# A change to a kernel

A Trainium2 kernel in Tile. Each change is traced through the code before it is run; then its result is given, and at the end why.

## The inputs

The reference program's inputs, by name, type and shape:

~~~text
x: float32 [8, 256, 512]
fside_S2_0: float32 [256]
ctx_2048: float32 [8, 256, 512]
mask_BxSx4224_bf0: bool [8, 256, 1056]
L0_attn_Wq: float32 [512, 512]
L0_attn_Wk: float32 [128, 512]
L0_attn_Wv: float32 [128, 512]
L0_attn_Wo: float32 [512, 512]
L0_attn_lambda_q1: float32 [16]
L0_attn_lambda_k1: float32 [16]
L0_attn_lambda_q2: float32 [16]
L0_attn_lambda_k2: float32 [16]
L0_attn_ln_w: float32 [32]
L0_xattn_k: float32 [32, 512]
L0_ffn_gate_up_proj: float32 [8, 704, 512]
L0_ffn_down_proj: float32 [8, 512, 352]
L0_ffn_router_w: float32 [8, 512]
L1_attn_w_qkv: float32 [1536, 512]
L1_attn_w_o: float32 [512, 512]
L1_xattn_wq: float32 [512, 512]
L1_xattn_wk: float32 [512, 512]
L1_xattn_wv: float32 [512, 512]
L1_xattn_wo: float32 [512, 512]
L1_ffn_W_gate: float32 [16, 512]
L1_ffn_W_qkv: float32 [1536, 512]
~~~

## The kernel

This version passes the check below. Parts that the changes do not touch are left out, as marked.

~~~python
# ... lines 1 to 4 stand in the diff
from concourse import mybir
from concourse._compat import with_exitstack
from concourse.masks import make_identity
F32 = mybir.dt.float32
BF16 = mybir.dt.bfloat16
AF = mybir.ActivationFunctionType
ALU = mybir.AluOpType
AX = mybir.AxisListType
PSUM = bass.MemoryType.PSUM
P = 128
B, S, D = 8, 256, 512
NT = B * S // P
TPG = 4
NG = NT // TPG
GT = TPG * P
KB = D // P
EPS = 1e-5
FAR = 1.0e30
H0, HD0 = 16, 16
LAMBDA_INIT = 0.8 - 0.6 * math.exp(-0.3 * 12)
H1, HD1 = 16, 32
NHEAD = 8
NH = S // NHEAD
E, FF = 8, 352
FCH = [(0, 128), (128, 128), (256, 96)]
KPAD = 128 + D
NB = 2 * B * S // P + E - 1
NS = 2 * B * S // P + E // 2
# ... lines 33 to 38 stand in the diff
    xin = a["x"].rearrange("b s d -> (b s) d").rearrange("(t p) d -> p t d", p=P)
    cin = a["ctx_2048"].rearrange("b s d -> (b s) d").rearrange("(t p) d -> p t d", p=P)
    xout = out.rearrange("b s d -> (b s) d").rearrange("(t p) d -> p t d", p=P)
    const = ctx.enter_context(tc.tile_pool(name="const", bufs=1))
    small = ctx.enter_context(tc.tile_pool(name="small", bufs=4))
    def x_tiles(pool):
        return [pool.tile([P, D], F32, tag=f"x{t}", name=f"x{t}") for t in range(NT)]
    rt = ctx.enter_context(tc.tile_pool(name="m_rt", bufs=1))
    x = []
    x_first = ExitStack()
    x.extend(x_tiles(x_first.enter_context(tc.tile_pool(name="xa", bufs=1))))
# ... lines 50 to 53 left out
    ident = const.tile([P, P], F32, tag="ident", name="ident")
    make_identity(nc, ident)
    ident_b = const.tile([P, P], BF16, tag="ident_b", name="ident_b")
    nc.vector.tensor_copy(ident_b, ident)
    pick = const.tile([P, 32], F32, tag="pick", name="pick")
    nc.vector.tensor_reduce(pick, ident.rearrange("p (s j) -> p j s", s=4), AX.X, ALU.add)
    ones_v = const.tile([P, 32], F32, tag="ones_v", name="ones_v")
    nc.gpsimd.memset(ones_v, 1.0)
    neg_half = const.tile([P, H1], F32, tag="neg_half", name="neg_half")
    nc.gpsimd.memset(neg_half, -0.5)
    dram = ctx.enter_context(tc.tile_pool(name="dram", bufs=1, space=bass.MemoryType.DRAM))
    filters = dram.tile([NH, P, KPAD], F32, tag="filters", name="filters")
    xd = dram.tile([NT, P, D], F32, tag="xd", name="xd")
# ... lines 67 to 72 stand in the diff
            nc.sync.dma_start(
                out=filters[h : h + n],
                in_=a["L0_xattn_k"][h : h + n].unsqueeze(1).broadcast_to([n, P, KPAD]),
            )
    def toeplitz(h):
        flat = filters[h].rearrange("m c -> (m c)")[KPAD - D :]
        return flat.rearrange("(m c) -> m c", c=KPAD - 1)[:, :D]
    flip = [0]
    def evacuate(dst, src):
# ... lines 82 to 86 left out
    def wait_for(ins, name, reason):
        tc.add_manual_dep(
# ... lines 89 to 91 left out
            reason=reason,
        )
    def load_w(slot, at, src, cols, behind=None):
        view = slot[:, at : at + KB * cols].rearrange("p (k c) -> p k c", k=KB)
        ins = nc.sync.dma_start(out=view, in_=src.rearrange("(k p) c -> p k c", p=P))
        if behind:
            wait_for(ins.ins, behind, "not among the tokens' transfers")
# ... lines 99 to 103 left out
    def moments(mv, src):
        st = small.tile([P, 6], F32, tag="bn_st", name="bn_st")
        nc.vector.bn_stats(out=st, in_=src)
        nc.vector.bn_aggr(out=mv, in_=st)
    def norm_later(dst, src, later=lambda f: f()):
# ... lines 109 to 117 left out
    def transpose(psum, dst, src, tag="tr"):
        pt = psum.tile([P, KB, P], F32, tag=tag, name="pt")
        for k in range(KB):
            nc.tensor.transpose(pt[:, k, :], src[:, k * P : (k + 1) * P], ident)
        evacuate(dst, pt)
    def project(ps, lhsT, rhs, n=KB):
        for k in range(n):
            nc.tensor.matmul(ps, lhsT=lhsT(k), rhs=rhs(k), start=(k == 0), stop=(k == n - 1))
    MM, TR = 0.86, 0.45
    def product_steps(tile, lhsT, rhs, done):
        ps = []
        def step(k):
            if k == 0:
                ps.append(tile())
            nc.tensor.matmul(
                ps[0], lhsT=lhsT(k), rhs=rhs(k), start=(k == 0), stop=(k == KB - 1)
            )
            if k == KB - 1:
                done(ps[0])
        return [(MM, lambda k=k: step(k)) for k in range(KB)]
    def turned(pools, dst, src, tag="mm"):
        pt = pools.tile([P, KB, P], F32, tag=tag, name="pt")
# ... lines 140 to 150 stand in the diff
        r = work.tile([P, D], F32, tag="row", name="res", bufs=3)
        nc.vector.tensor_tensor(r, ps, x[t], ALU.add)
        at(1, "mid", norm_later(x[t], r, lambda f: at(0, "end", f)))
    class Pipeline:
        def __init__(self):
            self.steps = []
        def push(self, *stages):
            self.steps.append(list(stages))
            for step in reversed(self.steps):
                step.pop(0)()
            self.steps = [step for step in self.steps if step]
# ... lines 162 to 166 left out
    def diff_attention():
# ... lines 168 to 170 left out
        wk = load_w(w, 2048, a["L0_attn_Wk"], P)
        wq_in = load_w(w, 0, a["L0_attn_Wq"], D)
        wv = load_w(w, 2560, a["L0_attn_Wv"], P)
        wo = w[:, 3072:5120].rearrange("p (k c) -> p k c", k=KB)
# ... lines 175 to 190 left out
        wq = w[:, 5120:7168].rearrange("p (k c) -> p k c", k=KB)
# ... lines 192 to 199 left out
        half = const.tile([P, 2], F32, tag="half", name="half")
# ... lines 201 to 223 left out
            qT = work.tile([P, KB, GT], F32, tag="qT", name="qT")
# ... lines 225 to 229 left out
                    ps.append(pools.tile([P, TPG, P], F32, tag="mm", name="ps_v"))
# ... lines 231 to 247 left out
                        lambda: pools.tile([P, GT], F32, tag="mm", name="ps_k"),
# ... lines 249 to 293 left out
                ps = pools.tile([P, 2, 4], F32, tag="mm", name="ps_ss")
# ... lines 295 to 303 left out
                at(0, "end", lambda: nc.gpsimd.tensor_tensor(rr, rr, neg_half[:, :8], ALU.pow))
# ... lines 305 to 307 left out
                pt = pools.tile([P, 2, P], F32, tag="mm", name="pt_rr")
# ... lines 309 to 322 left out
        last = []
# ... lines 324 to 336 left out
                ps = pools.tile([P, H0], F32, tag="mm", name="ps_ss")
# ... lines 338 to 344 left out
                    wide[i] = work.tile([P, H0, 32], F32, tag="wide", name="wide")
# ... lines 346 to 354 left out
                pt = pools.tile([P, KB, P], F32, tag="mm", name="pt_rr")
# ... lines 356 to 363 left out
                at(1, "fill", out_tile(work, pools, t0 + i, yT, at))
# ... lines 365 to 370 left out
    def long_conv(router, load_experts, xh, ch, ps_t, meanwhile):
        skip = a["fside_S2_0"]
        with ExitStack() as st:
            work = st.enter_context(
                tc.tile_pool(name="c_work", bufs=2, side="right", reuse_waits="tile")
            )
            psum = st.enter_context(tc.tile_pool(name="c_ps", bufs=6, space=PSUM))
# ... lines 378 to 383 left out
            def turn(t):
                transpose(ps_t, xh[t % 2][:, :, t // 2, :], x[t])
# ... lines 386 to 397 left out
                kv = work.tile([P, KB, B, NHEAD, NHEAD], F32, tag="kv", name="kv")
# ... lines 399 to 448 left out
    def first_max(pool, p, n, iota, val, onehot):
        m = p.shape[1]
        shape = [P, m, n]
        nc.vector.tensor_reduce(val, p, AX.X, ALU.max)
        c = pool.tile(shape, F32, tag="fm", name="fm")
        nc.vector.tensor_tensor(c, p, val.unsqueeze(2).broadcast_to(shape), ALU.is_equal)
        nc.vector.tensor_tensor(c, c, iota.unsqueeze(1).broadcast_to(shape), ALU.mult)
        at = pool.tile([P, m], F32, tag="fm_at", name="fm_at")
        nc.vector.tensor_reduce(at, c, AX.X, ALU.min)
        nc.vector.tensor_tensor(
            onehot,
            iota.unsqueeze(1).broadcast_to(shape),
            at.unsqueeze(2).broadcast_to(shape),
            ALU.is_equal,
        )
    def softmax_small(pool, p, n):
        m = p.shape[1]
        shape = [P, m, n]
        mx = pool.tile([P, m], F32, tag="sm_mx", name="sm_mx")
        nc.vector.tensor_reduce(mx, p, AX.X, ALU.max)
        nc.vector.tensor_tensor(p, p, mx.unsqueeze(2).broadcast_to(shape), ALU.subtract)
        nc.scalar.activation(p, p, AF.Exp)
        nc.vector.tensor_reduce(mx, p, AX.X, ALU.add)
        nc.vector.reciprocal(mx, mx)
        nc.vector.tensor_tensor(p, p, mx.unsqueeze(2).broadcast_to(shape), ALU.mult)
    def index_row(pool, n, name):
        r = pool.tile([P, n], F32, tag=name, name=name)
        nc.gpsimd.iota(
            r,
            pattern=[[1, n]],
            base=-n,
            channel_multiplier=0,
            allow_small_or_imprecise_dtypes=True,
        )
        return r
    def experts(rt):
        wide = ExitStack()
# ... lines 486 to 506 left out
        idx = index_row(rt, E, "idx_e")
        before = rt.tile([P, P], F32, tag="before", name="before")
        ones = rt.tile([P, P], F32, tag="ones_m", name="ones_m")
        base = rt.tile([P, E], F32, tag="base", name="base")
        taken = rt.tile([P, PH, E], F32, tag="taken", name="taken")
        v12 = rt.tile([P, 2, NT], F32, tag="v12", name="v12")
        slots = rt.tile([P, 2, NT], mybir.dt.int32, tag="slots", name="slots")
# ... lines 514 to 591 left out
                def choose():
                    norm(PH - 1)
                    lg = rt.tile(shape, F32, tag="lg", name="lg", bufs=2)
                    nc.vector.tensor_tensor(
                        lg,
                        mv[:, :, 0:1].broadcast_to(shape),
                        csum.unsqueeze(1).broadcast_to(shape),
                        ALU.mult,
                    )
                    nc.vector.tensor_tensor(lg, raw, lg, ALU.subtract)
                    nc.vector.tensor_tensor(
                        lg, lg, rstd.unsqueeze(2).broadcast_to(shape), ALU.mult
                    )
                    softmax_small(rt, lg, E)
                    first_max(rt, lg, E, idx, v1, o1)
                    nc.vector.scalar_tensor_tensor(lg, o1, -2.0, lg, ALU.mult, ALU.add)
                    first_max(rt, lg, E, idx, v2, o2)
                    nc.vector.tensor_tensor(o, o1, o2, ALU.add)
                    for i in range(1, PH):
                        nc.vector.tensor_tensor(
                            taken[:, i, :], taken[:, i - 1, :], o[:, i - 1, :], ALU.add
                        )
                def send():
                    ps = ps_t.tile(shape, F32, tag="tr", name="ps_pl")
                    nc.tensor.matmul(ps, lhsT=before, rhs=o, start=True, stop=False)
                    nc.tensor.matmul(ps, lhsT=ones, rhs=taken, start=False, stop=True)
                    place = rt.tile(shape, F32, tag="place", name="place", bufs=2)
                    nc.vector.tensor_tensor(
                        place, ps, base.unsqueeze(1).broadcast_to(shape), ALU.add
                    )
                    for j, oj in enumerate((o1, o2)):
                        nc.vector.tensor_tensor(oj, oj, place, ALU.mult)
                        sj = rt.tile([P, PH], F32, tag="sj", name="sj", bufs=2)
                        nc.vector.tensor_reduce(sj, oj, AX.X, ALU.add)
                        nc.vector.tensor_copy(slots[:, j, half:NT:2], sj)
                    why = "every token has its own slots"
                    for i, t in enumerate(tiles):
                        for j in range(2):
                            ins = nc.gpsimd.indirect_dma_start(
                                out=xs[:, :],
                                out_offset=bass.IndirectOffsetOnAxis(
                                    ap=slots[:, j, t : t + 1], axis=0
                                ),
                                in_=xn[i],
                                in_offset=None,
                            )
                            for group in ("dispatch0", "dispatch1"):
                                tc.declare_no_dep(ins.ins, group=group, reason=why)
                            tc.add_to_no_dep_group(f"dispatch{half}", ins.ins)
                            if half == 0:
                                sent.append(ins.ins.name)
# ... lines 643 to 700 left out
            ex = rt.tile([P, NB], F32, tag="ex", name="ex")[:, :count]
# ... lines 702 to 705 left out
            row = rt.tile([P, NB], F32, tag="row", name="row_b")[:, :count]
# ... lines 707 to 737 left out
        def blocks(ps_t, buffers, late_tokens, meanwhile):
            with ExitStack() as st:
                late = st.enter_context(tc.tile_pool(name="m_dn", bufs=1, side="right", reuse_waits="tile"))
                work = st.enter_context(tc.tile_pool(name="m_work", bufs=2, side="right", reuse_waits="tile"))
                psum = st.enter_context(tc.tile_pool(name="m_ps", bufs=2, space=PSUM))
                xb, behind = {}, []
                why = "made on the chip by a minimum with the last one"
                def load(b):
                    half = int(b >= NE)
                    n = b - half * NE
                    e = nc.values_load(
                        tables["ex", half][0:1, n : n + 1],
                        engines=(mybir.EngineType.PE,),
                        min_val=0,
                        max_val=E - 1,
                        skip_runtime_bounds_check_because=why,
                    )
                    row = nc.values_load(
                        tables["row", half][0:1, n : n + 1],
                        engines=(mybir.EngineType.SP,),
                        min_val=0,
                        max_val=E * ROWS - P,
                        skip_runtime_bounds_check_because=why,
                    )
                    to = buffers[b % len(buffers)]
                    ins = nc.sync.dma_start(out=to, in_=xs[bass.ds(row, P), :])
                    if half == 0:
                        tc.declare_no_dep(
                            ins.ins,
                            group="dispatch1",
                            reason="all slots of these blocks are of tokens of the first half",
                        )
                        for name in sent:
                            wait_for(ins.ins, name, "the tokens of the first half")
                    xb[b] = e, row, to
# ... lines 773 to 783 left out
                def turn(b):
                    xT[b] = work.tile([P, KB, P], F32, tag="xT", name="xT_b")
                    if b < NE:
                        turned(ps_t, xT[b], xb[b][2], "tr")
                    else:
                        transpose(ps_t, xT[b], xb[b][2])
# ... lines 790 to 873 left out
                count = nc.values_load(
                    tables["count"][0:1, 0:1],
                    min_val=0,
                    max_val=NB - NE,
                    skip_runtime_bounds_check_because="a count of blocks",
# ... lines 879 to 890 left out
        def combine(t, buffers):
# ... lines 892 to 894 left out
            def load():
                nc.sync.dma_start(out=x[t], in_=xd[t])
                for j in range(2):
                    nc.gpsimd.indirect_dma_start(
                        out=y[j],
                        out_offset=None,
                        in_=ys[:, :],
                        in_offset=bass.IndirectOffsetOnAxis(ap=slots[:, j, t : t + 1], axis=0),
                    )
            def add(later=lambda f: f()):
                for j in range(2):
                    nc.vector.scalar_tensor_tensor(
                        x[t], y[j], v12[:, j, t : t + 1], x[t], ALU.mult, ALU.add
# ... lines 908 to 914 stand in the diff
            mybir.EngineType.DVE,
            mybir.EngineType.Activation,
            mybir.EngineType.Pool,
        }
        with ExitStack() as st:
            work = st.enter_context(tc.tile_pool(name=f"{name}_work", bufs=2))
            ps_sc = st.enter_context(tc.tile_pool(name=f"{name}_sc", bufs=1, space=PSUM))
            ps_pv = st.enter_context(tc.tile_pool(name=f"{name}_pv", bufs=1, space=PSUM))
            pools = st.enter_context(tc.tile_pool(name=f"{name}_ps", bufs=3, space=PSUM))
            st.enter_context(tc.manual_schedule(engines=engines))
            neg, terms = [], []
            for i in range(2):
                neg.append(work.tile([P, 3, 4, upb], F32, tag=f"neg{i}", name="neg", bufs=1))
# ... lines 928 to 938 left out
            def maxima(u):
                g, b, c = unit(u)
                q, k, _ = groups[g]
                ps = ps_sc.tile([P, 4, D], F32, tag="sc", name="ps_q")
                block = ps[:, :, : 3 * P].rearrange("p s (j k) -> p s j k", j=3)
                for j, (i, keys) in enumerate(((0, 0), (1, 1), (1, 0))):
                    for s in range(4):
                        rows = slice(32 * s, 32 * s + 32)
# ... lines 947 to 953 left out
                d = work.tile([P, 3, 4, P], F32, tag="rows", name="rows", bufs=1 if name == "s" else 2)
# ... lines 955 to 979 left out
            def turn(n):
                ps = pools.tile([P, 2, P], F32, tag="mm", name="ps_n")
                for i in range(2):
                    for s in range(4):
                        nc.tensor.matmul(
                            ps[32 * s : 32 * s + 32, i, :],
                            lhsT=terms[n % 2][:, i, s, :],
                            rhs=ident_b,
                            start=True,
                            stop=True,
                        )
                negT[n] = work.tile([P, S], BF16, tag="negT", name="negT")
                nc.scalar.copy(negT[n], ps.rearrange("p i c -> p (i c)"))
# ... lines 993 to 995 left out
                ps = ps_sc.tile([P, 4, D], F32, tag="sc", name="ps_k")
# ... lines 997 to 1030 left out
            def products(u):
# ... lines 1032 to 1034 left out
                late = u >= units - upb
# ... lines 1036 to 1048 left out
                first = p[:, 0:3:2] if late else p[:, 0:4:3]
# ... lines 1050 to 1062 left out
                if gather:
                    gather(work, pools, at, yT[u // upb], u // upb, c, ps[:, 0, :], r)
                else:
                    nc.vector.tensor_tensor(yT[u // upb][:, c, :], ps[:, 0, :], r, ALU.mult)
            upg = 2 * upb
            units = upg * NG
            wait = upb + 1
            lag = wait + 1
            now = [0]
            events = {}
# ... lines 1073 to 1079 stand in the diff
                    events.setdefault((now[0] + slots, place), []).append(f)
            def happen(place):
                for f in events.pop((now[0], place), []):
                    f()
            def fill(budget):
                while budget > 0.3:
                    if not current:
                        if after and after[0][0] <= now[0]:
                            due[0] = units + 99
                            current.extend(after.pop(0)[1])
# ... lines 1090 to 1102 left out
            def need(slot):
# ... lines 1104 to 1169 left out
    def feature_block(pools, r, xT, w, at, c, scale=1.0):
        cs = slice(at + c * P, at + (c + 1) * P)
        return product_steps(
            lambda: pools.tile([P, GT], F32, tag="mm", name="ps_f"),
            lambda k: w[:, k, cs],
            lambda k: xT[0][:, k, :],
            lambda ps: nc.scalar.mul(r[:, c, :], ps, scale),
        )
    def token_block(pools, xT, w, at, ti, done):
        return product_steps(
            lambda: pools.tile([P, D], F32, tag="mm", name="ps_t"),
            lambda k: xT[0][:, k, ti * P : (ti + 1) * P],
            lambda k: w[:, k, at : at + D],
            done,
        )
    def out_block(pools, yT, i, w, done):
        return product_steps(
            lambda: pools.tile([P, D], F32, tag="mm", name="ps_o"),
# ... lines 1188 to 1195 left out
    def self_attention(wqkv, wo, arrive):
        for steps in zip(*[arrive(t) for t in range(TPG)]):
            for f in steps:
                f()
        def prepare(work, pools, g, at, here):
            qT = work.tile([P, KB, GT], F32, tag="qT", name="qT")
# ... lines 1202 to 1207 left out
            if g + 1 < NG:
                for ti in range(TPG):
                    load, add, norm = arrive((g + 1) * TPG + ti)
                    first = max(0, 2 * KB * g - 1 + ti)
# ... lines 1212 to 1214 left out
            for ti in range(TPG):
                need.append(
                    (
                        5 + ti // 2 * (4 if g == NG - 1 else 2),
                        token_block(
                            pools, xT, wqkv, 2 * D, ti,
                            lambda ps, ti=ti: nc.scalar.copy(v[:, ti, :], ps),
# ... lines 1222 to 1241 left out
    def quadrants(m):
        return [[m[:, 2 * j : 2 * j + 2, i * S : (i + 1) * S] for j in range(2)] for i in range(2)]
    def seven_weights(work, w, eng):
        (a11, a12), (a21, a22) = quadrants(w)
        sums = [work.tile([P, 2, S], F32, tag="ws", name="ws", bufs=9) for _ in range(3)]
        eng.tensor_tensor(sums[0], a21, a22, ALU.add)
        eng.tensor_tensor(sums[1], sums[0], a11, ALU.subtract)
        eng.tensor_tensor(sums[2], a12, sums[1], ALU.subtract)
        eng.tensor_tensor(a21, a11, a21, ALU.subtract)
# ... lines 1251 to 1262 stand in the diff
            rows, cols = (tokens, weights) if token_major else (weights, tokens)
            for i in range(2):
                project(
                    ps[:, i, :],
                    lambda k: rows[n][:, k, i * P : (i + 1) * P],
                    lambda k: cols[n][:, k, :],
                    n=2,
                )
# ... lines 1271 to 1288 stand in the diff
            sc, sm = [], []
            def scores():
                for i in range(2):
                    ps = ps_s.tile([P, 2 * S], F32, tag="sc", name="ps_x")
                    q = lambda k: qT[:, k, q0 + i * P : q0 + (i + 1) * P]
                    project(ps[:, :S], q, lambda k: ctxT[:, k, :])
                    project(ps[:, S:], q, lambda k: kT[:, k, q0 : q0 + S])
                    mx = small.tile([P, 1], F32, tag="xmx", name="xmx")
                    nc.vector.tensor_reduce(mx, ps, AX.X, ALU.max, negate=True)
                    nc.vector.tensor_scalar(mx, mx, scale, None, ALU.mult)
                    sc.append(work.tile([P, 2 * S], F32, tag="sc", name="sc_x"))
                    sm.append(small.tile([P, 1], F32, tag="xsm", name="xsm"))
                    nc.scalar.activation(sc[i], ps, AF.Exp, bias=mx, scale=scale, accum_out=sm[i])
                    nc.vector.reciprocal(sm[i], sm[i])
            def products():
# ... lines 1304 to 1306 left out
                yT.append(work.tile([P, KB, S], F32, tag="yT", name="yT_x", bufs=1))
                for f in range(0, KB, 2):
                    po = pools.tile([P, 2, S], F32, tag="pv", name="po_x", bufs=2)
                    for i in range(2):
                        cols = slice((f + i) * P, (f + i + 1) * P)
                        project(
# ... lines 1313 to 1315 left out
                        )
                    nc.scalar.copy(yT[0][:, f : f + 2, :], po)
            def out():
                for i in range(2):
                    ps = pools.tile([P, D], F32, tag="mm", name="ps_o")
                    project(
# ... lines 1322 to 1328 stand in the diff
            return scores, products, out
        with ExitStack() as st:
            work = st.enter_context(tc.tile_pool(name="x_work", bufs=2))
            pools = st.enter_context(tc.tile_pool(name="x_ps", bufs=4, space=PSUM))
            ps_s = st.enter_context(tc.tile_pool(name="x_pss", bufs=2, space=PSUM))
            wq7 = seven_weights(work, wq, nc.vector)
            wk7 = seven_weights(work, wk, nc.gpsimd)
            wv7 = seven_weights(work, wv, nc.gpsimd)
            pipe = Pipeline()
            for g in range(NG):
                ctxs = []
                for n in range(2 * g, 2 * g + 2):
                    cx = work.tile([P, 2, D], F32, tag="cx", name="cx_x")
                    nc.sync.dma_start(out=cx, in_=cin[:, 2 * n : 2 * n + 2, :])
                    ctxT = work.tile([P, KB, S], F32, tag="ctxT", name="ctxT_x")
                    nc.sync.dma_start(out=ctxT, in_=ctx_d[:, :, n * S : (n + 1) * S])
                    ctxs.append((cx, ctxT))
                xT = work.tile([P, KB, GT], F32, tag="xT", name="xT", bufs=1)
                for ti in range(TPG):
                    transpose(pools, xT[:, :, ti * P : (ti + 1) * P], x[g * TPG + ti], "mm")
                x7 = seven_tokens(work, xT)
                qT = work.tile([P, KB, GT], F32, tag="qT", name="qT", bufs=1)
# ... lines 1351 to 1359 stand in the diff
                for n, (cx, ctxT) in zip(range(2 * g, 2 * g + 2), ctxs):
                    pipe.push(*batch(work, pools, ps_s, n, qT, kT, v, cx, ctxT))
            pipe.flush()
    def routed_weights(w):
# ... lines 1364 to 1442 stand in the diff
                ps = pools.tile([P, KB, P], F32, tag="mm", name="ps_y")
                for k in range(KB):
                    nc.tensor.transpose(ps[:, k, :], yT[:, k, i * P : (i + 1) * P], ident)
                add_norm_later(work, t, ps.rearrange("p k d -> p (k d)"), at)
                at(1, "mid", lambda: nc.sync.dma_start(out=xout[:, t, :], in_=x[t]))
            for i in range(2):
# ... lines 1449 to 1455 stand in the diff
        pool = st_self.enter_context(
            tc.tile_pool(name="w_self", bufs=1, side="right", reuse_waits="tile")
        )
        w = pool.tile([P, 2 * half], F32, tag="w", name="w_l1a")
        with ExitStack() as st_blocks:
            pool = st_blocks.enter_context(
                tc.tile_pool(name="c_half", bufs=1, side="right", reuse_waits="tile")
            )
            first = pool.tile([P, 2 * half], F32, tag="first", name="first_h")
            ps_t = st_blocks.enter_context(tc.tile_pool(name="c_pst", bufs=2, space=PSUM))
# ... lines 1466 to 1486 left out
        x[:] = x_tiles(ctx.enter_context(tc.tile_pool(name="xb", bufs=1)))
        st_cross = ExitStack()
        pool = st_cross.enter_context(tc.tile_pool(name="w_cross", bufs=1))
        w_x = pool.tile([P, 8192], F32, tag="w", name="w_l1x")
        w_cross = []
        def arrive(t):
            load, add, norm = combine(t, w_x)
            def last():
                norm()
                if t == NT - 1:
# ... lines 1497 to 1507 stand in the diff
    "ctx_2048",
    "L0_attn_lambda_q1",
    "L0_attn_lambda_k1",
    "L0_attn_lambda_q2",
    "L0_attn_lambda_k2",
    "L0_attn_ln_w",
# ... lines 1514 to 1551 left out
~~~

## The check

Each version is built for the chip and then run in the instruction-level simulator with its race detector on. The run must end, and the outputs must be finite and agree with the reference within bounds. A version can fail by a data race, a semaphore race, a deadlock, NaN or inf, wrong values, a read of memory that it has not written, or a refusal by the build. The simulator fills memory that was never written with NaN and refuses most reads of bytes that still belong to an earlier tile. Tile gives a tile its slot at its first write; tiles of one tag take their slots in the order in which the code first writes them, while other ready work may be reordered; a deadlock over slots is found when the kernel is built.

## Change 1, to the kernel above

~~~diff
--- before.py
+++ after.py
@@ -1,4 +1,5 @@
 import math
+from bisect import insort
 from contextlib import ExitStack
 import concourse.bass as bass
 import concourse.tile as tile
@@ -33,6 +34,7 @@
 ROWS = B * S + P
 PH = NT // 2
 NE = (PH * 2 * P - E * (P - 1) - 1) // P + 1
+NKB = PH + H1 - 1
 @with_exitstack
 def decoder_kernel(ctx: ExitStack, tc: tile.TileContext, a: dict, out: bass.AP):
     nc = tc.nc
@@ -67,6 +69,7 @@
     xs = dram.tile([E * ROWS, D], F32, tag="xs", name="xs")
     ys = dram.tile([E * ROWS, D], F32, tag="ys", name="ys")
     ctx_d = dram.tile([P, KB, B * S], F32, tag="ctx_d", name="ctx_d")
+    kv_d = [dram.tile([NKB * P, 2 * HD1], F32, tag=f"kv{i}", name=f"kv{i}") for i in range(2)]
     def spread_filters():
         n = NH // 4
         for h in range(0, NH, n):
@@ -140,11 +143,11 @@
         for k in range(KB):
             nc.tensor.transpose(pt[:, k, :], src[:, k * P : (k + 1) * P], ident)
         nc.scalar.copy(dst, pt)
-    def turned_group(work, pools, g):
+    def turned_group(work, pools, g, tag="xT"):
         xT = []
         def step(ti):
             if ti == 0:
-                xT.append(work.tile([P, KB, GT], F32, tag="xT", name="xT", bufs=1))
+                xT.append(work.tile([P, KB, GT], F32, tag=tag, name="xT", bufs=1))
             turned(pools, xT[0][:, :, ti * P : (ti + 1) * P], x[g * TPG + ti])
         return xT, [(0, [(TR, lambda ti=ti: step(ti))]) for ti in range(TPG)]
     def add_norm_later(work, t, ps, at):
@@ -908,7 +911,7 @@
                     )
                 norm.append(norm_later(x[t], x[t], later))
             return load, add, lambda: norm[0]()
-        return clear_slots, load_experts, load_gu_last, router, blocks, combine, wide
+        return clear_slots, load_experts, load_gu_last, router, blocks, combine, wide, (before, ones)
     def causal_attention(name, prepare, finish, upb=KB, gather=None):
         engines = {
             mybir.EngineType.PE,
@@ -1073,7 +1076,9 @@
             queue, after, current = [], [], []
             due = [0]
             def at(slots, place, f):
-                if place == "fill":
+                if place == "due":
+                    at(slots, "start", lambda: insort(queue, f, key=lambda piece: piece[0]))
+                elif place == "fill":
                     after.append((now[0] + slots, f))
                     after.sort(key=lambda piece: piece[0])
                 else:
@@ -1251,12 +1256,12 @@
         return a11, a12, sums[1], a21, a22, sums[0], sums[2]
     def seven_tokens(work, xT):
         (b11, b21), (b12, b22) = quadrants(xT)
-        t = work.tile([P, 4, 2, S], F32, tag="ts", name="ts", bufs=1)
+        t = work.tile([P, 3, 2, S], F32, tag="ts", name="ts", bufs=1)
         nc.vector.tensor_tensor(t[:, 0], b12, b11, ALU.subtract)
-        nc.gpsimd.tensor_tensor(t[:, 2], b22, b12, ALU.subtract)
         nc.vector.tensor_tensor(t[:, 1], b22, t[:, 0], ALU.subtract)
-        nc.vector.tensor_tensor(t[:, 3], b21, t[:, 1], ALU.subtract)
-        return b11, b21, t[:, 1], t[:, 2], t[:, 3], t[:, 0], b22
+        nc.gpsimd.tensor_tensor(b12, b22, b12, ALU.subtract)
+        nc.vector.tensor_tensor(t[:, 2], b21, t[:, 1], ALU.subtract)
+        return b11, b21, t[:, 1], b12, t[:, 2], t[:, 0], b22
     def seven_products(work, pools, weights, tokens, dst, token_major=False):
         def product(n):
             ps = pools.tile([P, 2, S], F32, tag="mm", name="ps_7")
@@ -1271,18 +1276,19 @@
             return ps
         def part(name):
             return work.tile([P, 2, S], F32, tag=name, name=name, bufs=1)
-        p1, u2, u3 = part("p1"), part("u2"), part("u3")
+        p1, u2 = part("p1"), part("u2")
         add = lambda out, ps, other: nc.vector.tensor_tensor(out, ps, other, ALU.add)
         nc.scalar.copy(p1, product(0))
         add(dst(0, 0), product(1), p1)
         add(u2, product(2), p1)
+        u3 = part("p1")
         add(u3, product(3), u2)
         add(dst(1, 0), product(4), u3)
         ps = product(5)
         add(dst(1, 1), ps, u3)
         add(u2, ps, u2)
         add(dst(0, 1), product(6), u2)
-    def cross_attention(wq, wk, wv, wo):
+    def cross_attention(wq, wk, wv, wo, half):
         scale = D**-0.5
         def batch(work, pools, ps_s, n, qT, kT, v, cx, ctxT):
             q0 = n % 2 * S
@@ -1322,7 +1328,7 @@
                         ps, lambda k: yT[0][:, k, i * P : (i + 1) * P], lambda k: wo[:, k, :]
                     )
                     t = 2 * n + i
-                    r = work.tile([P, D], F32, tag="row", name="res")
+                    r = work.tile([P, D], F32, tag="row", name="res", bufs=3)
                     nc.vector.scalar_tensor_tensor(r, ps, sm[i], x[t], ALU.mult, ALU.add)
                     layernorm(x[t], r)
             yT = []
@@ -1351,9 +1357,27 @@
                 q = quadrants(qT)
                 seven_products(work, pools, wq7, x7, lambda i, l: q[l][i])
                 pipe.flush()
+                if g == NG - 1:
+                    steps = half.blocks(work, pools, evacuate)
+                    for f in steps[: NKB // 2]:
+                        f()
                 kT = work.tile([P, KB, GT], F32, tag="kT", name="kT", bufs=1)
                 k = quadrants(kT)
                 seven_products(work, pools, wk7, x7, lambda i, l: k[l][i])
+                if 0 < g < NG - 1:
+                    for ti in range(TPG):
+                        xt = work.tile([P, KB, P], F32, tag="xT_b", name="xT_g")
+                        transpose(pools, xt, x[(g - 1) * TPG + ti], "mm")
+                        half.gate(pools, (g - 1) * TPG + ti, lambda k: xt[:, k, :])
+                if g == NG - 2:
+                    half.choose()
+                    half.places(pools)
+                    half.send(range(PH))
+                if g == NG - 1:
+                    for f in steps[NKB // 2 :]:
+                        f()
+                    for t in range(PH):
+                        half.gather(t)
                 v = work.tile([P, TPG, D], F32, tag="v", name="v_x", bufs=1)
                 vq = quadrants(v)
                 seven_products(work, pools, wv7, x7, lambda i, l: vq[i][l], True)
@@ -1364,79 +1388,207 @@
         return load_w(w, 0, a["L1_ffn_W_qkv"], 3 * D), load_w(
             w, 3 * D * KB, a["L1_ffn_W_gate"], H1
         )
-    def routed_attention(wqkv, wg):
-        idx = index_row(const, H1, "idx_h")
+    class Heads:
+        def __init__(self, pool, counting, wqkv, wg, first, kv):
+            self.pool, self.first, self.kv, self.wg = pool, first, kv, wg
+            self.before, self.ones = counting
+            self.w = wqkv[:, :, D:].rearrange("p k (a h d) -> p k h a d", a=2, d=HD1)
+            self.logits = pool.tile([P, PH, H1], F32, tag="logits", name="logits")
+            self.top = pool.tile([P, PH], F32, tag=f"top{first}", name="top")
+            self.slots = pool.tile([P, PH], mybir.dt.int32, tag=f"slots{first}", name="slots_h")
+            self.heads = pool.tile([P, NKB], mybir.dt.int32, tag=f"heads{first}", name="i_head")
+            self.rows = kv_d[first // PH]
+        def tile(self, shape, name):
+            return self.pool.tile([P, *shape], F32, tag=name, name=name)
+        def gate(self, pools, t, xT):
+            ps = pools.tile([P, H1], F32, tag="mm", name="ps_g")
+            project(ps, xT, lambda k: self.wg[:, k, :])
+            nc.vector.tensor_copy(self.logits[:, t - self.first, :], ps)
+        def choose(self):
+            self.ind = self.tile([PH, H1], "ind")
+            softmax_small(self.pool, self.logits, H1)
+            first_max(self.pool, self.logits, H1, idx_h, self.top, self.ind)
+            self.taken = self.tile([PH, H1], "taken_h")
+            nc.vector.memset(self.taken[:, 0, :], 0.0)
+            for i in range(1, PH):
+                nc.vector.tensor_tensor(
+                    self.taken[:, i, :], self.taken[:, i - 1, :], self.ind[:, i - 1, :], ALU.add
+                )
+            self.all = self.tile([H1], "all_h")
+            nc.vector.tensor_tensor(
+                self.all, self.taken[:, PH - 1, :], self.ind[:, PH - 1, :], ALU.add
+            )
+        def places(self, pools):
+            ps = pools.tile([P, PH + 1, H1], F32, tag="mm", name="ps_pl")
+            nc.tensor.matmul(ps[:, PH, :], lhsT=self.ones, rhs=self.all, start=True, stop=True)
+            nc.tensor.matmul(ps[:, :PH, :], lhsT=self.before, rhs=self.ind, start=True, stop=False)
+            nc.tensor.matmul(ps[:, :PH, :], lhsT=self.ones, rhs=self.taken, start=False, stop=True)
+            shape = [P, H1, PH]
+            c = self.tile([NKB, H1], "c_h").rearrange("p b h -> p (b h)")[:, : H1 * PH].rearrange("p (m n) -> p m n", n=PH)
+            n = self.tile([H1], "n_h")
+            nc.vector.tensor_copy(n, ps[:, PH, :])
+            nc.vector.tensor_tensor(
+                c,
+                n.unsqueeze(2).broadcast_to(shape),
+                full_h.unsqueeze(1).broadcast_to(shape),
+                ALU.is_gt,
+            )
+            nb = self.tile([H1], "nb_h")
+            nc.vector.tensor_reduce(nb, c, AX.X, ALU.add)
+            shape = [P, H1, H1]
+            c = self.tile([NKB, H1], "c_h").rearrange("p b h -> p (b h)")[:, : H1 * H1].rearrange("p (m n) -> p m n", n=H1)
+            nc.vector.tensor_tensor(c, nb.unsqueeze(1).broadcast_to(shape), upto, ALU.mult)
+            end = self.tile([H1], "end_h")
+            nc.vector.tensor_reduce(end, c, AX.X, ALU.add)
+            base = self.tile([H1], "base_h")
+            nc.vector.tensor_tensor(base, end, nb, ALU.subtract)
+            nc.vector.tensor_scalar(base, base, float(P), None, ALU.mult)
+            place = self.tile([PH, H1], "place_h")
+            nc.vector.tensor_tensor(
+                place, ps[:, :PH, :], base.unsqueeze(1).broadcast_to([P, PH, H1]), ALU.add
+            )
+            nc.vector.tensor_tensor(place, place, self.ind, ALU.mult)
+            slot = self.tile([PH], "slot_h")
+            nc.vector.tensor_reduce(slot, place, AX.X, ALU.add)
+            nc.vector.tensor_copy(self.slots, slot)
+            shape = [P, NKB, H1]
+            c = self.tile([NKB, H1], "c_h").rearrange("p b h -> p (b h)")[:, : NKB * H1].rearrange("p (m n) -> p m n", n=H1)
+            nc.vector.tensor_tensor(
+                c,
+                end.unsqueeze(1).broadcast_to(shape),
+                blk_h.unsqueeze(2).broadcast_to(shape),
+                ALU.is_le,
+            )
+            ex = self.tile([NKB], "ex_h")
+            nc.vector.tensor_reduce(ex, c, AX.X, ALU.add)
+            nc.vector.tensor_scalar(ex, ex, float(H1 - 1), None, ALU.min)
+            nc.vector.tensor_copy(self.heads, ex)
+        def send(self, tiles):
+            for i in tiles:
+                ins = nc.gpsimd.indirect_dma_start(
+                    out=xs[:, :],
+                    out_offset=bass.IndirectOffsetOnAxis(ap=self.slots[:, i : i + 1], axis=0),
+                    in_=x[self.first + i],
+                    in_offset=None,
+                )
+                if self.first == 0:
+                    tc.declare_no_dep(ins.ins, group="heads", reason="every token has its own slot")
+                    tc.add_to_no_dep_group("heads", ins.ins)
+        def blocks(self, work, pools, copy):
+            xb, xT, out = {}, {}, []
+            def load(b):
+                if b < NKB:
+                    xb[b] = work.tile([P, D], F32, tag="row", name="xb_h", bufs=3)
+                    nc.sync.dma_start(out=xb[b], in_=xs[b * P : (b + 1) * P, :])
+            def turn(b):
+                if b < NKB:
+                    pt = pools.tile([P, KB, P], F32, tag="mm", name="pt_h")
+                    for k in range(KB):
+                        nc.tensor.transpose(pt[:, k, :], xb[b][:, k * P : (k + 1) * P], ident)
+                    xT[b] = work.tile([P, KB, P], F32, tag="xT_b", name="xT_h")
+                    copy(xT[b], pt)
+                    del xb[b]
+                    load(b + 3)
+            def step(b):
+                if b == 0:
+                    for i in range(3):
+                        load(i)
+                    turn(0)
+                turn(b + 1)
+                e = nc.values_load(
+                    self.heads[0:1, b : b + 1],
+                    engines=(mybir.EngineType.PE,),
+                    min_val=0,
+                    max_val=H1 - 1,
+                    skip_runtime_bounds_check_because="made on the chip by a minimum with the last one",
+                )
+                if b % 8 == 0:
+                    out.append(pools.tile([P, 8, 2, HD1], F32, tag="mm", name="ps_kv"))
+                xT_b = xT.pop(b)
+                for k in range(KB):
+                    nc.tensor.matmul(
+                        out[-1][:, b % 8],
+                        lhsT=xT_b[:, k, :],
+                        rhs=self.w[:, k, bass.ds(e, 1)],
+                        start=(k == 0),
+                        stop=(k == KB - 1),
+                    )
+                n = b % 8 + 1
+                if n == 8 or b == NKB - 1:
+                    y = work.tile([P, 8, 2 * HD1], F32, tag="sc", name="kv_b")
+                    copy(y[:, :n], out.pop()[:, :n].rearrange("p b a d -> p b (a d)"))
+                    rows = self.rows[(b + 1 - n) * P : (b + 1) * P, :]
+                    nc.sync.dma_start(out=rows.rearrange("(b p) c -> p b c", p=P), in_=y[:, :n])
+            return [lambda b=b: step(b) for b in range(NKB)]
+        def gather(self, t):
+            i = t - self.first
+            nc.gpsimd.indirect_dma_start(
+                out=self.kv[:, t, :],
+                out_offset=None,
+                in_=self.rows[:, :],
+                in_offset=bass.IndirectOffsetOnAxis(ap=self.slots[:, i : i + 1], axis=0),
+            )
+    def routed_attention(wqkv, wg, halves, kv):
         def prepare(work, pools, g, at, here):
             qT = work.tile([P, KB, GT], F32, tag="qT", name="qT")
             kT = work.tile([P, GT], F32, tag="kT1", name="kT1")
             v = work.tile([P, TPG, HD1], F32, tag="v1", name="v1_r")
-            k4 = work.tile([P, TPG, 4, HD1], F32, tag="k4", name="k4")
-            ind = work.tile([P, TPG, H1], F32, tag="ind", name="ind")
-            itop = work.tile([P, TPG, H1], F32, tag="itop", name="itop")
-            def gates():
-                ps = pools.tile([P, TPG, H1], F32, tag="mm", name="ps_g")
-                for ti in range(TPG):
-                    project(
-                        ps[:, ti, :],
-                        lambda k: xT[0][:, k, ti * P : (ti + 1) * P],
-                        lambda k: wg[:, k, :],
-                    )
-                gate = work.tile([P, TPG, H1], F32, tag="gate", name="gate")
-                nc.vector.tensor_copy(gate, ps)
-                softmax_small(work, gate, H1)
-                top = work.tile([P, TPG], F32, tag="top", name="top")
-                first_max(work, gate, H1, idx, top, ind)
+            tiles = slice(g * TPG, (g + 1) * TPG)
+            half = halves[g // 2]
+            def keys_turned():
+                rows = kv[:, tiles, :]
+                k4 = work.tile([P, TPG, 4, HD1], F32, tag="k4", name="k4")
+                shape = [P, TPG, 4, HD1]
+                nc.scalar.copy(k4, rows[:, :, :HD1].unsqueeze(2).broadcast_to(shape))
+                top = half.top[:, g % 2 * TPG : (g % 2 + 1) * TPG]
                 nc.vector.tensor_tensor(
-                    itop, ind, top.unsqueeze(2).broadcast_to([P, TPG, H1]), ALU.mult
-                )
-            def chosen(dst, ps, by):
-                sel = work.tile([P, H1, HD1], F32, tag="sel", name="sel")
-                nc.vector.tensor_tensor(
-                    sel,
-                    ps.rearrange("p (h d) -> p h d", d=HD1),
-                    by.unsqueeze(2).broadcast_to([P, H1, HD1]),
-                    ALU.mult,
-                )
-                nc.vector.tensor_reduce(dst, sel.rearrange("p h d -> p d h"), AX.X, ALU.add)
-            def key(ti, ps):
-                k = k4[:, ti]
-                chosen(k[:, 0, :], ps, ind[:, ti, :])
-                nc.vector.tensor_copy(k[:, 1:4, :], k[:, 0:1, :].broadcast_to([P, 3, HD1]))
-            def keys_turned():
+                    v, rows[:, :, HD1:], top.unsqueeze(2).broadcast_to([P, TPG, HD1]), ALU.mult
+                )
                 pt = pools.tile([P, TPG, P], F32, tag="mm", name="pt_k")
                 for ti in range(TPG):
                     nc.tensor.transpose(
                         pt[:, ti, :], k4[:, ti].rearrange("p r d -> p (r d)"), ident
                     )
                 nc.scalar.copy(kT, pt.rearrange("p t q -> p (t q)"))
-            xT, need = turned_group(work, pools, g)
-            need.append((0, [(0.8, gates)]))
+            if g < 2:
+                xT, need = turned_group(work, pools, g)
+            else:
+                xT, need = late[g], []
             need.append((0, feature_block(pools, qT, xT, wqkv, 0, 0, HD1**-0.5)))
-            for ti in range(TPG):
-                need.append(
-                    (0, token_block(pools, xT, wqkv, D, ti, lambda ps, ti=ti: key(ti, ps)))
-                )
-            for c in range(1, 3):
-                need.append((0, feature_block(pools, qT, xT, wqkv, 0, c, HD1**-0.5)))
-            need.append((0, [(TR, keys_turned)]))
-            for c in range(3, KB):
+            keys = [(TR, keys_turned)]
+            if g < 2:
+                need.append((0, keys))
+            else:
+                at(2 * KB * g - 1 - here, "due", (2 * KB * g, keys))
+            for c in range(1, KB):
                 need.append((c, feature_block(pools, qT, xT, wqkv, 0, c, HD1**-0.5)))
-            for ti in range(TPG):
-                need.append(
-                    (
-                        5 + ti // 2 * (4 if g == NG - 1 else 2),
-                        token_block(
-                            pools, xT, wqkv, 2 * D, ti,
-                            lambda ps, ti=ti: chosen(v[:, ti, :], ps, itop[:, ti, :]),
-                        ),
-                    )
-                )
+            if g == 0:
+                other = halves[1]
+                for n in range(2, NG):
+                    late[n], turns = turned_group(work, pools, n, f"xT{n}")
+                    for ti, (_, steps) in enumerate(turns):
+                        t = n * TPG + ti
+                        tokens = lambda k, n=n, ti=ti: late[n][0][:, k, ti * P : (ti + 1) * P]
+                        gate = lambda t=t, tokens=tokens: other.gate(pools, t, tokens)
+                        need.append((n + ti // 2, steps + [(0.2, gate)]))
+                at(4, "mid", other.choose)
+                at(5, "fill", [(0.4, lambda: other.places(pools))])
+                for i in range(PH):
+                    at(6 + i // 2, ("mid", "end")[i % 2], lambda i=i: other.send([i]))
+                steps = other.blocks(work, pools, nc.scalar.copy)
+                for i in range(4):
+                    piece = [(1.0, f) for f in steps[NKB * i // 4 : NKB * (i + 1) // 4]]
+                    at(10, "due", (11 + i, piece))
+                for i in range(PH):
+                    at(14 + i // TPG, "end", lambda i=i: other.gather(PH + i))
+            need.sort(key=lambda piece: piece[0])
             return (
                 need,
                 lambda rows, c, at, n: qT[rows, c, at : at + n],
                 lambda rows, c, at, n: kT[rows, at : at + n],
                 lambda k, h: v[:, k, :],
             )
+        late = {}
         def finish(work, pools, t0, yT, at):
             def out(i):
                 t = t0 + i
@@ -1449,7 +1601,7 @@
                 at(1, "fill", [(TR, lambda i=i: out(i))])
             return 2 * TR
         causal_attention("r", prepare, finish)
-    clear_slots, load_experts, load_gu_last, router, blocks, combine, wide = experts(rt)
+    clear_slots, load_experts, load_gu_last, router, blocks, combine, wide, counting = experts(rt)
     diff_attention()
     with ExitStack() as st_self:
         half = B * P * KB
@@ -1497,11 +1649,37 @@
                     w_cross.extend(cross_weights(w_x))
             return load, add, last
         self_attention(*w_self, arrive)
-    with tc.tile_pool(name="w_routed", bufs=1, side="right") as pool:
+    with ExitStack() as st:
+        pool = st.enter_context(tc.tile_pool(name="w_routed", bufs=1, side="right"))
         w_routed = routed_weights(pool.tile([P, 6400], F32, tag="w", name="w_l1f"))
-        cross_attention(*w_cross)
+        pool = st.enter_context(tc.tile_pool(name="h_rt", bufs=1, side="right"))
+        idx_h = index_row(pool, H1, "idx_h")
+        full_h = pool.tile([P, PH], F32, tag="full_h", name="full_h")
+        blk_h = pool.tile([P, NKB], F32, tag="blk_h", name="blk_h")
+        for row, step in ((full_h, P), (blk_h, 1)):
+            nc.gpsimd.iota(
+                row,
+                pattern=[[step, row.shape[-1]]],
+                base=0,
+                channel_multiplier=0,
+                allow_small_or_imprecise_dtypes=True,
+            )
+        upto = pool.tile([P, H1, H1], F32, tag="upto", name="upto")
+        nc.gpsimd.memset(upto, 1.0)
+        nc.gpsimd.affine_select(
+            out=upto,
+            in_=upto,
+            compare_op=ALU.is_ge,
+            fill=0.0,
+            base=0,
+            pattern=[[1, H1], [-1, H1]],
+            channel_multiplier=0,
+        )
+        kv = pool.tile([P, NT, 2 * HD1], F32, tag="kv", name="kv_t")
+        halves = [Heads(pool, counting, *w_routed, i * PH, kv) for i in range(2)]
+        cross_attention(*w_cross, halves[0])
         st_cross.close()
-        routed_attention(*w_routed)
+        routed_attention(*w_routed, halves, kv)
 _AS_IS = [
     "x",
     "fside_S2_0",
~~~

### Trace

1. Hunks in order.
- Header: `insort`, `NKB = PH + H1 - 1` = 8+16-1 = 23, and DRAM tiles `kv0`, `kv1` of [2944, 64].
- `turned_group` takes a tag. `experts` also returns `(before, ones)`. `at` gains the place "due".
- `seven_tokens`: `t` goes from 4 parts to 3, and b12 is overwritten. `seven_products`: `u3` takes tag "p1".
- `cross_attention`: "row" gets 3 buffers; gates, choice, sends, 23 blocks and gathers are inserted.
- `Heads` is new. `routed_attention` reads keys and values from `kv`. The last hunk opens pool `h_rt` with constants.

2. `seven_tokens`. Is b12 destroyed while needed? `t[:, 0] = b12 - b11` is written earlier in code, so the Pool write of b12 must follow that read, and Tile tracks it. `t[:, 1]` uses b22 and t0, and `t[:, 2]` uses b21 and t1. The tuple is b11, b21, t1, b22-b12, b21-t1, t0, b22, the old seven values. The printed code uses `xT` only through `x7`. The values are unchanged.

3. `u3 = part("p1")` with `bufs=1`. The last reader of p1 is `add(u2, product(2), p1)`, and u3's first write is `add(u3, product(3), u2)` after it. No p1 access follows, so the slot is released and no cycle forms.

4. Block count. With 1024 tokens and 16 heads, the sum of ceil(n/128) is at most floor((1024+16*127)/128) = floor(3056/128) = 23 = NKB. `full_h` holds 0,128,...,896; n=1 gives 1, n=129 gives 2, n=1024 gives 8. `upto` keeps i-j >= 0, so `end[m]` sums heads 0..m. base = (end-nb)*128. `ex` counts ends <= b, which is the owning head, and spare blocks clip to 15. `c_h` has 368 elements against uses of 128, 256 and 368. These indices agree.

5. Places. `before.T @ ind` plus `ones.T @ taken` is the router's form. The fill of `before` is left out; the router adds a base in the same way. PSUM tile [P,9,16] is 576 bytes, one bank. The group at index PH is complete (start and stop) before the next `start=True` clears the bank's bits, and clearing leaves data. The Trainium skill's PSUM page says a first matmul clears bits, not data, so the count survives. The second group's two matmuls are adjacent in code, with no other start in this tile between them.

6. `ps_kv` [P,8,2,32] is 512 fp32, exactly one bank. Each b has four matmuls from start to stop before the next b, so no two groups are open together. Weight columns from D onward split as (a h d) = 2*16*32 = 1024: a=0 keys, a=1 values. `self.w[:, k, bass.ds(e, 1)]` is 1*2*32 = 64 elements, matching the output's 64. The moving operand's partitions come from dim 0.

7. Shared tags of the two `Heads`. Both `logits` tiles are made in `__init__` with one slot. Half 0 writes at g=1,2 and finishes in `choose` at g=2. Half 1 first writes in the routed stage, so slot order equals write order. `ind`, `taken_h`, `all_h` of half 0 end in `places`. `slots`, `top` and `heads` carry `first` in the tag, so later gathers keep theirs.

8. Cross loop.
- g=0: nothing.
- g=1: `pipe.flush()` finishes batches 0,1, so x[0..3] are final; tiles 0..3 are gated.
- g=2: x[4..7] are final and gated, then choose, places, send 0..7.
- g=3: eleven steps, kT, twelve steps, gathers. Every half-0 token is final before its send.

9. Buffers in blocks. Step 0 loads 0,1,2; turn(0) loads 3 after reading xb[0]; turn(1) loads 4. Mid: step 10 turns 11 and loads 14, leaving 12,13,14 in the three "row" slots. The kT products take no "row", and the residuals were flushed before. Last: turn(23) does nothing. "xT_b" holds b and b+1. `ps_kv` for b=8..10 stays open over the kT products, leaving three of four "mm" banks. Tile allots from free slots, so this does not block. Banks: 4 mm + 2 pv + 2 sc = 8.

10. Rows written: b=7 writes 0..1023, b=15 writes 1024..2047, b=22 writes n=7, 2048..2943. Every gathered slot is covered. The DRAM dependency on `self.rows` makes the gather wait.

11. `xs`. The "heads" group removes edges only among half-0 sends, whose slots are distinct; edges to the routed experts' reads and to the block loads stay. Half-1 sends carry no exemption and wait for half-0 loads. Are padding rows ever unwritten? Blocks read rows 0..2943 whole, while only 1024 are sent. Old expert data is finite; the rest depends on `clear_slots`, whose body is left out. The experts' blocks also read unfilled padding at data-dependent rows, so they need clearing, but its extent is not printed. This stays an open risk.

12. Routed timing, upg=8. Half-1 gates are due at 2..4, and choose is at slot 4 "mid". Places is a fill at 5, and the first send is at 6 "mid". Could fill be late? `fill` takes a due `after` piece as soon as `current` is empty, and all group-0 pieces are due by 4; the budget is left out. Sends end at slot 9, and blocks enter at slot 10 with dues 11..14. Gathers of tiles 8..11 are at 14 "end" and 12..15 at 15 "end". Keys of group 2 enter at 15 "start" and those of group 3 at 23, both after their gathers. Whether `need(14)` runs before 14 "end" is unprinted, though the dues are built for it.

13. `late[2]` and `late[3]` fill by slots 3 and 4, before group 2's own products. Their tags xT2, xT3 are separate from xT. x[8..15] are sent in slots 6..9, before group 2's outputs change them. Banks: sc 4 + pv 1 + mm 3 = 8; an open `ps_kv`, one open product or `pt_h`, and `ps_n` make three.

14. `keys_turned`: k4 copies 32 key columns four times with an [P,4,4,32] pattern, and v = rows * top, the former `itop` weighting. Pool touches no PSUM: in the changed lines its uses are iota, memset, affine_select, SBUF subtraction and DMA.

15. Space in cross: x 32 KiB, w_cross 32, w_routed 25, work about 98, h_rt about 10: near 197 of about 208 KiB, leaving about 11 for const, small and rt. Those are partly unprinted, so no exact total forms.

16. Weighing. No printed line gives a certain fault. The riskiest new access is the half-1 send of `self.slots` at slot 6, which rests on the fill of `places` at 5 (`after[0][0] <= now[0]`); next are the padding rows of `xs` and the space. The index arithmetic, tags and orders agree, so a pass is expected.

Verdict before the run: it passes the check (chance of passing: 75 in 100).

### Result

The version passed the check. It also gave the right result on a Trainium2 chip.

## Why change 1 passed

A near version read memory that it had not written, or went out of bounds:

~~~text
RuntimeError: Attempt to read data for sbuf tensor top_11841 (id: 1313) accessed memory that's potentially conflicting with
  - w_l1a_5072 (line 1611, id: 453)
~~~

From that version to this one:

~~~diff
--- before.py
+++ after.py
@@ -1564,5 +1564,5 @@
                 need.append((c, feature_block(pools, qT, xT, wqkv, 0, c, HD1**-0.5)))
             if g == 0:
-                half = halves[1]
+                other = halves[1]
                 for n in range(2, NG):
                     late[n], turns = turned_group(work, pools, n, f"xT{n}")
@@ -1570,16 +1570,16 @@
                         t = n * TPG + ti
                         tokens = lambda k, n=n, ti=ti: late[n][0][:, k, ti * P : (ti + 1) * P]
-                        gate = lambda t=t, tokens=tokens: half.gate(pools, t, tokens)
+                        gate = lambda t=t, tokens=tokens: other.gate(pools, t, tokens)
                         need.append((n + ti // 2, steps + [(0.2, gate)]))
-                at(4, "mid", half.choose)
-                at(5, "fill", [(0.4, lambda: half.places(pools))])
+                at(4, "mid", other.choose)
+                at(5, "fill", [(0.4, lambda: other.places(pools))])
                 for i in range(PH):
-                    at(6 + i // 2, ("mid", "end")[i % 2], lambda i=i: half.send([i]))
-                steps = half.blocks(work, pools, nc.scalar.copy)
+                    at(6 + i // 2, ("mid", "end")[i % 2], lambda i=i: other.send([i]))
+                steps = other.blocks(work, pools, nc.scalar.copy)
                 for i in range(4):
                     piece = [(1.0, f) for f in steps[NKB * i // 4 : NKB * (i + 1) // 4]]
                     at(10, "due", (11 + i, piece))
                 for i in range(PH):
-                    at(14 + i // TPG, "end", lambda i=i: half.gather(PH + i))
+                    at(14 + i // TPG, "end", lambda i=i: other.gather(PH + i))
             need.sort(key=lambda piece: piece[0])
             return (
~~~

The easiest break is a Python name. In `prepare`, `half = halves[g // 2]` gives groups 0 and 1 the first half. `keys_turned` reads `half.top` only when its queued step runs, after `prepare` has returned. The second half's work, set up in the `g == 0` branch, uses a separate name, `other = halves[1]`, so `half` still means `halves[0]` when group 0's keys are made. Those `top` values were written by `half.choose()` at g=2 of the cross attention.

The near version wrote `half = halves[1]` in that branch. The closure then took `halves[1].top` for group 0. Its first writer is the choice placed by `at(4, "mid", ...)`, while group 0's keys are due at slot 0. The message fits: a read of `top_11841` meets bytes last held by `w_l1a_5072`, the self-attention's weights. It names the tile `top` but not which half; the renamed lines change only which half group 0's keys read, so it is the second half's. The deciding rule is Python's late binding of closures, from the code; the refusal of the stale read is the check's stated rule.

The trace in hindsight. The forecast was right, but the trace did not close this risk: step 14 took "v = rows * top" without asking which object `half` names when `keys_turned` runs. Steps 7, 8 and 12 supply what is needed: separate `top` tags, the first choice before the routed stage, the second at slot 4. Step 16 ranked the half-1 send as riskiest instead. Steps 5, 11, 12 and 15 rested partly on left-out lines: the fill of `before`, the body of `clear_slots`, the budget and `need`, and the remaining space. The pass settles space, and shows for the tested inputs that the padding rows and the order of blocks before gathers do no harm.

To carry over. When a change defers work through closures that read an enclosing name, look for any later rebinding of that name in the same function, and check which object's tile is read, and whether it is written, when the closure runs.
